# A change to a kernel

A Trainium2 kernel in raw Bass. Each change is traced through the code before it is run; then its result is given, and at the end why.

## The inputs

From the reference program:

~~~python
kernel_name = 'mk_flamingo_gated_d2_seqx_r8_74a391'
~~~

The reference program's inputs, by name, type and shape:

~~~text
x: float32 [8, 128, 128]
ctx_1024: float32 [8, 120, 128]
g_xattn: float32 [2]
g_ffn: float32 [2]
L0_xattn_ln_gamma: float32 [128]
L0_xattn_ln_beta: float32 [128]
L0_xattn_w_q: float32 [128, 1024]
L0_xattn_w_kv: float32 [128, 2048]
L0_xattn_w_out: float32 [1024, 128]
L0_xattn_b_out: float32 [128]
L0_xattn_gate: float32 [1]
L0_ffn_gate_w: float32 [128, 8]
L0_ffn_gate_b: float32 [8]
L0_ffn_w1: float32 [8, 128, 256]
L0_ffn_b1: float32 [8, 256]
L0_ffn_w2: float32 [8, 256, 128]
L0_ffn_b2: float32 [8, 128]
L1_xattn_Wq: float32 [128, 128]
L1_xattn_bq: float32 [128]
L1_xattn_Wk: float32 [128, 128]
L1_xattn_bk: float32 [128]
L1_xattn_Wv: float32 [128, 128]
L1_xattn_bv: float32 [128]
L1_ffn_Wr1: float32 [128, 32]
L1_ffn_br1: float32 [32]
L1_ffn_Wr2: float32 [32, 8]
L1_ffn_br2: float32 [8]
L1_ffn_Ws1: float32 [128, 512]
L1_ffn_bs1: float32 [512]
L1_ffn_Ws2: float32 [512, 128]
L1_ffn_bs2: float32 [128]
L1_ffn_We1: float32 [8, 128, 512]
L1_ffn_be1: float32 [8, 512]
L1_ffn_We2: float32 [8, 512, 128]
L1_ffn_be2: float32 [8, 128]
~~~

## The kernel

This version passes the check below. Parts that the changes do not touch are left out, as marked.

~~~python
import concourse.bass as bass
from concourse import mybir
from contextlib import ExitStack
F32 = mybir.dt.float32
F32R = mybir.dt.float32r
U32 = mybir.dt.uint32
ALU = mybir.AluOpType
ACT = mybir.ActivationFunctionType
AX = mybir.AxisListType.X
BANKS = 8
EPS = 1e-5
CUR=[None]; REC=[]
def _m(nc,dst,l,r,**k):
    REC.extend([CUR[0]]); return nc.tensor.matmul(dst,l,r,**k)
def _t(nc,*a,**k):
    REC.append(CUR[0]); return nc.tensor.transpose(*a,**k)
def flamingo_kernel(nc: bass.Bass, t, out: bass.AP):
    B, TOK, C = t["x"].shape
    SK = t["ctx_1024"].shape[1]
    INNER = t["L0_xattn_w_q"].shape[1]
    DH = 64
    H = INNER // DH
    CH = INNER // 128
    N = B * TOK
    HALF = N // 2
    HB = B // 2
    KHALF = HB * SK
    SCALE0 = float(DH) ** -0.5
    SCALE1 = float(C) ** -0.5
    E = t["L0_ffn_w1"].shape[0]
    HID0 = t["L0_ffn_w1"].shape[2]
    HC0 = HID0 // 128
    HID1 = t["L1_ffn_We1"].shape[2]
    HC1 = HID1 // 128
    R1 = t["L1_ffn_Wr1"].shape[1]
    HG = 4
    GROUPS = H // HG
    STEPS = B * GROUPS
    LT, LPV, LY = 3, 4, 7
    X0, X0N = "x", "x normed"
    schedule = []
    def expert_units(n, p):
        count = E if n == 1 else E + 1
        return [(n, p, (e if n == 1 else (e - 1) % count)) for e in range(count)]
    def route_items(n, p):
        return [("logits", n, p), ("top", n, p), ("weights", n, p), ("wT", n, p), ("b2", n, p)]
    def norm_items(n, p):
        return [("stats", n, p), ("xhat", n, p), ("xT", n, p)]
    units = expert_units(1, 0) + expert_units(1, 1) + expert_units(3, 0) + expert_units(3, 1)
    unit_at = {unit: u for u, unit in enumerate(units)}
    chunks_of = {1: HC0, 3: HC1}
    def add_units(mine, between):
        rest = list(between)
        def some():
            if rest:
                schedule.extend(rest.pop(0))
        for n, p, e in mine:
            u = unit_at[(n, p, e)]
            schedule.extend(("up", n, p, e, c) for c in range(chunks_of[n]))
            some()
            if u:
                schedule.append(("down", *units[u - 1]))
            some()
        return rest
    def one_by_one(items):
        return [[item] for item in items]
    schedule += [("ctxT", 0), ("split", "w_v", 0), ("split", "w_v", 1), ("ctxT", 1)]
    schedule += [("v0", 0, 0), ("v0", 0, 1), ("stats", X0, 0), ("v0", 1, 0), ("v0", 1, 1)]
    schedule += [("split", "w_k", 0), ("xhat", X0, 0), ("stats", X0, 1), ("v0", 2, 0), ("v0", 2, 1)]
    schedule += [("stats", X0N, 0), ("split", "w_k", 1), ("xhat", X0, 1), ("v0", 3, 0), ("v0", 3, 1)]
    schedule += [("cols",), ("xhat", X0N, 0), ("stats", X0N, 1), ("v0", 4, 0), ("v0", 4, 1)]
    schedule += [("split", "w_q", 0), ("xhat", X0N, 1), ("split", "w_q", 1)]
    schedule += [("v0", b, p) for b in range(5, B) for p in range(2)]
    for c in range(CH):
        schedule += [("k0", c, p) for p in range(2)]
        schedule += {3: [("xT", 0, 0)], 4: [("xT", 0, 1)], 5: [("xbias", 0)]}.get(c, [])
    for c in range(CH):
        schedule += [("q0", c, p) for p in range(2)]
        if c == CH - 2:
            schedule.append(("attend", 0))
    beside = norm_items(1, 0) + route_items(1, 0)
    first_done = HB * GROUPS - 1 + LY + 1
    tail = expert_units(1, 0)[:3]
    for i in range(1, STEPS + LY):
        schedule.append(("attend", i))
        if i in (6, 8, 10, 12):
            schedule.append(("split", "w1", (i - 6) // 2))
        if i >= first_done and beside:
            schedule.append(beside.pop(0))
        if i > STEPS and i % 2 == 0:
            add_units([tail.pop(0)], [])
    n_tail = 3 - len(tail)
    rest = add_units(expert_units(1, 0)[n_tail:], one_by_one(
        norm_items(1, 1) + route_items(1, 1) + [("k1", 0), ("v1", 0), ("k1", 1), ("v1", 1)]))
    attend1 = {p: norm_items(2, p) + [("q1", p), ("s1", p), ("pT1", p), ("o1", p)] for p in range(2)}
    into_ff1 = {p: norm_items(3, p) + [("xbias", 3, p), ("r1", p)] + route_items(3, p) for p in range(2)}
    splits = [("split", "we1", e) for e in [E, *range(E)]]
    chain = rest + [[], []] + one_by_one(attend1[0] + into_ff1[0])
    rest = add_units(expert_units(1, 1), [splits[k:k + 1] + items for k, items in enumerate(chain)])
    rest = add_units(expert_units(3, 0), rest + one_by_one(attend1[1] + into_ff1[1]))
    add_units(expert_units(3, 1), rest)
    schedule.append(("down", *units[-1]))
    def by_scalar(item):
        if item[0] == "v0":
            return item[2] == 1 or item[1] <= 4
        return item[2] == 1
    fill_at = {}
    fills_of_bank = [0] * BANKS
    def plan(key, bank):
        fill_at[key] = (bank, fills_of_bank[bank])
        fills_of_bank[bank] += 1
    FILLS = ("ctxT", "cols", "v0", "k0", "xT", "q0", "logits", "wT", "b2", "k1", "v1", "q1", "s1", "pT1", "o1",
             "r1", "up")
    turn = 0
    for item in schedule:
        if item[0] in FILLS:
            plan(item, turn % 6)
            turn += 1
        elif item[0] == "down":
            plan(item, 6 + unit_at[item[1:]] % 2)
        elif item[0] == "attend":
            i = item[1]
            if i < STEPS:
                plan(("s0", i), i % 2)
            if 0 <= i - LT < STEPS:
                plan(("pT0", i - LT), 2 + i % 2)
            if 0 <= i - LPV < STEPS and (i - LPV) % 2:
                plan(("o0", i - LPV), 4 + (i - LPV) // 2 % 2)
            if 0 <= i - LY < STEPS and (i - LY) % GROUPS == GROUPS - 1:
                plan(("y0", (i - LY) // GROUPS), 6 + (i - LY) // GROUPS % 2)
    with ExitStack() as ctx:
        def sb(name, shape, dt=F32):
            return ctx.enter_context(nc.sbuf_tensor(f"{name}_sb", shape, dt))
        def sem(name):
            return ctx.enter_context(nc.semaphore(name))
        bank = [ctx.enter_context(nc.psum_tensor(f"bank{i}", [128, 512], F32)) for i in range(BANKS)]
        bank_full = [sem(f"bank_full{i}") for i in range(BANKS)]
        bank_read = [sem(f"bank_read{i}") for i in range(BANKS)]
        def ps(key):
            return bank[fill_at[key][0]]
        def full(key):
            return bank_full[fill_at[key][0]]
        def read(key):
            return bank_read[fill_at[key][0]]
        def wait_full(eng, key):
            b, n = fill_at[key]
            eng.wait_ge(bank_full[b], n + 1)
        def wait_read(eng, key):
            b, n = fill_at[key]
            eng.wait_ge(bank_read[b], n + 1)
        def open_bank(eng, key):
            b, n = fill_at[key]
            if n:
                eng.wait_ge(bank_read[b], n)
            return bank[b]
        x = sb("x", [128, B, C])
        ctx_tok = sb("ctx_tok", [SK, B, C])
        ctxT = sb("ctxT", [C, B * SK])
        xnT_hi, xnT_lo = sb("xnT_hi", [C, N], F32R), sb("xnT_lo", [C, N], F32R)
        xhat = sb("xhat", [128, B, C])
        xnT = sb("xnT", [C, N])
        w_q = sb("w_q", [C, INNER])
        w_kv = sb("w_kv", [C, 2 * INNER])
        w_out = sb("w_out", [128, CH, C])
# ... lines 165 to 174 left out
        ROW_G = ROW_BS1 + HC1
        ROWS = ROW_G + 5
# ... lines 177 to 189 left out
        minus_half = sb("minus_half", [128, B])
        stats = sb("stats", [128, B, 6])
        mv = sb("mv", [128, B, 2])
        veps = sb("veps", [128, B])
        rstd = sb("rstd", [128, B])
        logits = sb("logits", [128, B, E])
        probs = sb("probs", [128, B, E])
        small = sb("small", [128, B])
        small2 = sb("small2", [128, B])
        psum1 = sb("psum1", [128, B])
        top = sb("top", [128, B, 8])
        top_at = sb("top_at", [128, B, 8], U32)
        top_atf = sb("top_atf", [128, B, 8])
# ... lines 203 to 206 left out
        with ExitStack() as turn1:
            def sb1(name, shape, dt=F32):
                return turn1.enter_context(nc.sbuf_tensor(f"{name}_sb", shape, dt))
# ... lines 210 to 231 left out
        v1 = sb("v1", [SK, B, C])
        p1 = sb("p1", [128, B, SK])
        pT1 = sb("pT1", [SK, B, 128])
        r1T = sb("r1T", [R1, N])
        oT = w_kv[:, :].rearrange("p (r c q) -> p r c q", r=2, q=128)
        pT0_in_w_q = w_q[0:SK, :].rearrange("p (r h q) -> p r h q", r=2, q=128)
        pT0 = [pT0_own[:, 0], pT0_own[:, 1], pT0_in_w_q[:, 0], pT0_in_w_q[:, 1]]
        split_turn = {0: 0, 1: 2, 3: 4}
        parts = {
            "w_v": (w_kv[:, INNER:], w_v_hi[:], w_v_lo[:]),
            "w_k": (w_kv[:, 0:INNER], w_k_hi[:], w_k_lo[:]),
            "w_q": (w_q[:], w_q_hi[:], w_q_lo[:]),
            "w1": tuple(w[:].rearrange("p e h -> p (e h)") for w in (w1, w1_hi, w1_lo)),
            "we1": tuple(w[:].rearrange("p e h -> p (e h)") for w in (we1, we1_hi, we1_lo)),
        }
        loaded = {}
        for name in ("ctx", "x", "w_v", "w_k", "w_q", "w_out", "cols", "w1", "w2", "we1", "we2", "wqkv1",
                     "router", "rows", "gates"):
            loaded[name] = sem(f"loaded_{name}")
# ... lines 251 to 271 left out
        router_exp = sem("router_exp")
        weights_ready = sem("weights_ready")
        stored = sem("stored")
        def half_of(p):
            return slice(HB * p, HB * (p + 1))
        def bcast_rows(src, rows):
            return src.rearrange("(a n) -> a n", a=1).partition_broadcast(rows)
        block = ctx.enter_context(nc.Block())
        LOAD_COUNT = {"cols": 8, "rows": 5, "gates": 3, "router": 5, "wqkv1": 3, "we1": 2, "we2": 2}
        def wait_loaded(eng, name):
            eng.wait_ge(loaded[name], 16 * LOAD_COUNT.get(name, 1))
        row = lambda v: v.rearrange("(a n) -> a n", a=1)
        @block.sync
        def _(sp):
            def load(dst, src, name):
                sp.dma_start(dst, src).then_inc(loaded[name], 16)
            load(ctx_tok[:], t["ctx_1024"].rearrange("b s c -> s b c"), "ctx")
            load(x[:], t["x"].rearrange("b s c -> s b c"), "x")
            load(w_kv[:, INNER:], t["L0_xattn_w_kv"][:, INNER:], "w_v")
            load(w_kv[:, 0:INNER], t["L0_xattn_w_kv"][:, 0:INNER], "w_k")
            load(w_q[:], t["L0_xattn_w_q"], "w_q")
            sp.wait_ge(zeroed, 1)
            load(col_rows[ROW_B1:ROW_BE1, :], t["L0_ffn_b1"].rearrange("e (k p) -> (e k) p", p=128), "cols")
            load(col_rows[ROW_BE1:ROW_BS1, :], t["L1_ffn_be1"].rearrange("e (k p) -> (e k) p", p=128), "cols")
            load(col_rows[ROW_BS1:ROW_G, :], t["L1_ffn_bs1"].rearrange("(k p) -> k p", p=128), "cols")
            load(col_rows[GAMMA:GAMMA + 1, :], row(t["L0_xattn_ln_gamma"]), "cols")
            load(col_rows[BETA:BETA + 1, :], row(t["L0_xattn_ln_beta"]), "cols")
            load(col_rows[BQ:BQ + 1, :], row(t["L1_xattn_bq"]), "cols")
            load(col_rows[BK:BK + 1, :], row(t["L1_xattn_bk"]), "cols")
            load(col_rows[BR1:BR1 + 1, 0:R1], row(t["L1_ffn_br1"]), "cols")
            load(gates[:, 0:2], bcast_rows(t["g_xattn"], 128), "gates")
            load(gates[:, 2:4], bcast_rows(t["g_ffn"], 128), "gates")
            load(gates[:, 4:5], bcast_rows(t["L0_xattn_gate"], 128), "gates")
            load(w_out[:], t["L0_xattn_w_out"].rearrange("(k p) c -> p k c", p=128), "w_out")
            load(w1[:], t["L0_ffn_w1"].rearrange("e c h -> c e h"), "w1")
            load(w2[:], t["L0_ffn_w2"].rearrange("e (k p) c -> p e k c", p=128), "w2")
            load(we2[:, 0:E], t["L1_ffn_We2"].rearrange("e (k p) c -> p e k c", p=128), "we2")
            load(we2[:, E], t["L1_ffn_Ws2"].rearrange("(k p) c -> p k c", p=128), "we2")
            wait_full(sp, ("s0", STEPS - 1))
            wait_full(sp, ("o0", STEPS - 1))
            load(we1[:, 0:E, :], t["L1_ffn_We1"].rearrange("e c h -> c e h"), "we1")
            load(we1[:, E, :], t["L1_ffn_Ws1"], "we1")
            wait_read(sp, ("down", *expert_units(3, 0)[-1]))
            sp.dma_start(out[0:HB].rearrange("b s c -> s b c"), x[:, 0:HB, :]).then_inc(stored, 16)
            for i in range(HB):
                sp.wait_ge(x_ready, i + 1)
                sp.dma_start(out[HB + i], x[:, HB + i, :]).then_inc(stored, 16)
            sp.wait_ge(stored, 16 * (1 + HB))
        @block.gpsimd
        def _(pool):
            nc.gpsimd.memset(col_rows[:], 0.0).then_inc(zeroed, 1)
            nc.gpsimd.memset(ident[:], 0.0).then_inc(pool_chain, 1)
            pool.wait_ge(pool_chain, 1)
            nc.gpsimd.affine_select(out=ident[:], in_=ident[:], compare_op=ALU.not_equal, fill=1.0,
                                    base=0, pattern=[[-1, 128]], channel_multiplier=1).then_inc(ident_ready, 1)
            nc.gpsimd.memset(minus_half[:], -0.5).then_inc(consts_ready, 1)
            for e in range(E):
                nc.gpsimd.memset(iota_e[:, e:e + 1], float(e)).then_inc(consts_ready, 1)
            pool.wait_ge(consts_ready, E + 1)
            def load(dst, src, name):
                pool.dma_start(dst, src).then_inc(loaded[name], 16)
            late = [
                (b_out_row[:], bcast_rows(t["L0_xattn_b_out"], 128), "rows"),
                (bv_row[:], bcast_rows(t["L1_xattn_bv"], SK), "rows"),
                (bs2_row[:], bcast_rows(t["L1_ffn_bs2"], 128), "rows"),
                (gate_b_row[:], bcast_rows(t["L0_ffn_gate_b"], 128), "rows"),
                (br2_row[:], bcast_rows(t["L1_ffn_br2"], 128), "rows"),
                (gate_w[:], t["L0_ffn_gate_w"], "router"),
                (wr1[:], t["L1_ffn_Wr1"], "router"),
                (wr2[:], t["L1_ffn_Wr2"], "router"),
                (b2_0[:], t["L0_ffn_b2"], "router"),
                (b2_1[:], t["L1_ffn_be2"], "router"),
                (wqkv1[:, 0], t["L1_xattn_Wq"], "wqkv1"),
                (wqkv1[:, 1], t["L1_xattn_Wk"], "wqkv1"),
                (wqkv1[:, 2], t["L1_xattn_Wv"], "wqkv1"),
            ]
            norms = splits = 0
            for item in schedule:
                if item[0] == "split":
                    splits += 1
                    if item[1] != "w_v":
                        raw, hi, lo = parts[item[1]]
                        at = slice(512 * item[2], 512 * (item[2] + 1))
                        pool.wait_ge(hi_ready, splits)
                        nc.gpsimd.tensor_tensor(lo[:, at], raw[:, at], hi[:, at].bitcast(F32), ALU.subtract) \
                            .then_inc(lo_ready_pool, 1)
                elif item[0] == "attend" and 0 <= item[1] - 1 < STEPS:
                    j = item[1] - 1
                    pool.wait_ge(recip_ready, j + 1)
                    nc.gpsimd.tensor_tensor(p0[:, j % 4], p0[:, j % 4], recip0[:, j % 2, :].unsqueeze(2)
                                            .broadcast_to([128, HG, SK]), ALU.mult).then_inc(probs_ready, 1)
                elif item[0] == "stats":
                    p = item[2]
                    bs = slice(HB * p, HB * (p + 1))
                    norms += 1
                    pool.wait_ge(var_ready, norms)
                    nc.gpsimd.tensor_tensor(rstd[:, bs], veps[:, bs], minus_half[:, bs], ALU.pow) \
                        .then_inc(rstd_ready, 1)
                    if norms == 4:
                        for dst, src, name in late:
                            load(dst, src, name)
        @block.scalar
        def _(act):
            def copy_out(key, dst, src):
                wait_full(act, key)
                nc.scalar.copy(dst, src).then_inc(read(key), 1)
            shifted = 0
            gates_done = False
            for item in schedule:
                kind = item[0]
                if kind == "split":
                    name, i = item[1:]
                    raw, hi, lo = parts[name]
                    at = slice(512 * i, 512 * (i + 1))
                    wait_loaded(act, name)
                    nc.scalar.copy(hi[:, at], raw[:, at]).then_inc(hi_ready, 1)
                elif kind == "v0" and by_scalar(item):
                    _, b, p = item
                    copy_out(item, v0[:, b, H // 2 * p:H // 2 * (p + 1), 0:DH],
                             ps(item)[0:SK, :].rearrange("p (h d) -> p h d", d=DH))
                elif kind == "k0" and item[2] == 1:
                    if not gates_done:
                        gates_done = True
                        wait_loaded(act, "gates")
                        nc.scalar.activation(tanhs[:], gates[:], ACT.Tanh).then_inc(tanh_ready, 1)
                    copy_out(item, kT[:, item[1], KHALF:2 * KHALF], ps(item)[:, 0:KHALF])
                elif kind == "q0" and item[2] == 1:
                    copy_out(item, qT[:, item[1], HALF:N], ps(item)[:, :])
                elif kind == "attend":
                    i = item[1]
                    j = i - LT
                    if 0 <= j < STEPS:
                        if j >= 4:
                            wait_full(act, ("o0", (j - 4) | 1))
                        copy_out(("pT0", j), pT0[j % 4],
                                 ps(("pT0", j))[0:SK, :].rearrange("p (h q) -> p h q", h=HG))
                    j = i - LPV
                    if 0 <= j < STEPS and j % 2:
                        b, half = j // GROUPS, (j % GROUPS) // 2
                        if b >= 2:
# ... lines 412 to 414 left out
                    if i < STEPS:
                        wait_read(act, ("s0", i))
                        nc.scalar.activation(p0[:, i % 4], p0[:, i % 4], ACT.Exp, scale=SCALE0) \
                            .then_inc(exps0_ready, 1)
                elif kind == "logits":
                    bs = half_of(item[2])
                    shifted += 1
                    act.wait_ge(router_in, shifted)
                    nc.scalar.activation(probs[:, bs], logits[:, bs], ACT.Exp).then_inc(router_exp, 1)
                elif kind == "top" and item[1] == 3:
                    bs = half_of(item[2])
                    shifted += 1
                    act.wait_ge(router_in, shifted)
                    nc.scalar.activation(small[:, bs], small2[:, bs], ACT.Exp, scale=0.5).then_inc(router_exp, 1)
                elif kind == "s1":
                    wait_read(act, item)
                    for b in range(HB * item[1], HB * (item[1] + 1)):
                        nc.scalar.activation(p1[:, b, :], p1[:, b, :], ACT.Exp, scale=SCALE1,
                                             accum_out=psum1[:, b:b + 1]).then_inc(probs1_ready, 1)
                elif kind == "pT1":
                    copy_out(item, pT1[:, half_of(item[1]), :],
                             ps(item)[0:SK, :].rearrange("p (b q) -> p b q", q=128))
                elif kind == "r1":
                    p = item[1]
                    wait_full(act, item)
                    nc.scalar.activation(r1T[:, HALF * p:HALF * (p + 1)], ps(item)[0:R1, :], ACT.Relu,
                                         bias=cols[0:R1, BR1:BR1 + 1]).then_inc(read(item), 1)
                elif kind == "up":
# ... lines 443 to 447 left out
                    if n == 1:
                        col = ROW_B1 + e * HC0 + c
                    else:
                        col = (ROW_BE1 + e * HC1 if e < E else ROW_BS1) + c
                    nc.scalar.activation(hT[:, u % 2, c, :], ps(item)[:, :], ACT.Relu if n == 1 else ACT.Silu,
                                         bias=cols[:, col:col + 1]).then_inc(read(item), 1)
        @block.vector
        def _(dve):
            chain = [0]
            def link(ins):
                chain[0] += 1
                ins.then_inc(dve_chain, 1)
                dve.wait_ge(dve_chain, chain[0])
            def copy_out(key, dst, src):
                wait_full(dve, key)
                nc.vector.tensor_copy(dst, src).then_inc(read(key), 1)
            def split_two(raw, hi, lo, signal):
                link(nc.vector.tensor_copy(hi, raw))
                nc.vector.tensor_tensor(lo, raw, hi.bitcast(F32), ALU.subtract).then_inc(signal, 1)
            def attend(i):
                if i < STEPS:
                    key = ("s0", i)
                    s = ps(key)[:, 0:HG * SK].rearrange("p (h k) -> p h k", h=HG)
                    wait_full(dve, key)
                    link(nc.vector.tensor_reduce(negmax[:, i % 2, :], s, AX, ALU.max))
                    if i >= 4:
                        wait_full(dve, ("pT0", i - 4))
                    nc.vector.tensor_tensor(p0[:, i % 4], s, negmax[:, i % 2, :].unsqueeze(2)
                                            .broadcast_to([128, HG, SK]), ALU.subtract).then_inc(read(key), 1)
                j = i - 1
                if 0 <= j < STEPS:
                    dve.wait_ge(exps0_ready, j + 1)
                    link(nc.vector.tensor_reduce(sum0[:, j % 2, :], p0[:, j % 4], AX, ALU.add))
                    if j >= 2:
                        dve.wait_ge(probs_ready, j - 1)
                    nc.vector.reciprocal(recip0[:, j % 2, :], sum0[:, j % 2, :]).then_inc(recip_ready, 1)
                j = i - LY
                if 0 <= j < STEPS and j % GROUPS == GROUPS - 1:
                    b = j // GROUPS
                    key = ("y0", b)
                    wait_full(dve, key)
                    nc.vector.scalar_tensor_tensor(out=x[:, b, :], in0=ps(key)[:, 0:C], scalar=gA[:, 0:1],
                                                   in1=x[:, b, :], op0=ALU.mult, op1=ALU.add) \
                        .then_inc(read(key), 1)
                    wait_read(dve, key)
            norms = 0
            exps = 0
            probs1 = 0
            splits = 0
            for item in schedule:
                kind = item[0]
                if kind == "ctxT":
                    at = slice(KHALF * item[1], KHALF * (item[1] + 1))
                    copy_out(item, ctxT[:, at], ps(item)[:, 0:KHALF])
                    wait_read(dve, item)
                    split_two(ctxT[:, at], ctxT_hi[:, at], ctxT_lo[:, at], ctx_split)
                    if item[1] == 1:
                        wait_loaded(dve, "x")
                elif kind == "split":
                    splits += 1
                    if item[1] == "w_v":
                        raw, hi, lo = parts[item[1]]
                        at = slice(512 * item[2], 512 * (item[2] + 1))
                        dve.wait_ge(hi_ready, splits)
                        nc.vector.tensor_tensor(lo[:, at], raw[:, at], hi[:, at].bitcast(F32), ALU.subtract) \
                            .then_inc(lo_ready_dve, 1)
                elif kind == "cols":
                    copy_out(item, cols[:], ps(item)[:, 0:ROWS])
                elif kind == "v0" and not by_scalar(item):
                    _, b, p = item
                    copy_out(item, v0[:, b, H // 2 * p:H // 2 * (p + 1), 0:DH],
                             ps(item)[0:SK, :].rearrange("p (h d) -> p h d", d=DH))
                elif kind == "k0" and item[2] == 0:
                    copy_out(item, kT[:, item[1], 0:KHALF], ps(item)[:, 0:KHALF])
                elif kind == "q0" and item[2] == 0:
                    copy_out(item, qT[:, item[1], 0:HALF], ps(item)[:, :])
                elif kind == "stats":
                    _, n, p = item
                    src = xhat if n == X0N else x
                    bs = half_of(p)
                    for b in range(bs.start, bs.stop):
                        last = nc.vector.bn_stats(stats[:, b, :], src[:, b, :])
                    link(last)
                    for b in range(bs.start, bs.stop):
                        last = nc.vector.bn_aggr(mv[:, b, :], stats[:, b, :])
                    link(last)
                    nc.vector.tensor_scalar(veps[:, bs], mv[:, bs, 1], EPS, None, ALU.add).then_inc(var_ready, 1)
                elif kind == "xhat":
                    _, n, p = item
                    src = xhat if n == X0N else x
                    norms += 1
                    dve.wait_ge(rstd_ready, norms)
                    for b in range(HB * p, HB * (p + 1)):
                        last = nc.vector.tensor_scalar(xhat[:, b, :], src[:, b, :], mv[:, b, 0:1],
                                                       rstd[:, b:b + 1], ALU.subtract, ALU.mult)
                    if n == X0:
                        link(last)
                    else:
                        last.then_inc(xhat_ready, 1)
                elif kind == "xT":
                    _, n, p = item
                    dst = xnT[:, HALF * p:HALF * (p + 1)]
                    wait_full(dve, item)
                    if n == 0:
                        wait_read(dve, ("cols",))
                        nc.vector.tensor_scalar(dst, ps(item)[:, :], cols[:, GAMMA:GAMMA + 1],
                                                cols[:, BETA:BETA + 1], ALU.mult, ALU.add).then_inc(read(item), 1)
                    else:
                        nc.vector.tensor_copy(dst, ps(item)[:, :]).then_inc(read(item), 1)
                    if n in split_turn:
                        wait_read(dve, item)
                        at = slice(HALF * p, HALF * (p + 1))
                        split_two(dst, xnT_hi[:, at], xnT_lo[:, at], x_split)
                elif kind == "xbias":
                    if item[1] == 0:
                        dve.wait_ge(tanh_ready, 1)
                        link(nc.vector.tensor_tensor(gA[:], tanhs[:, 0:1], tanhs[:, 4:5], ALU.mult))
                        wait_loaded(dve, "rows")
                        bias, gate, bs = b_out_row, gA[:, 0:1], slice(0, B)
                    else:
                        bias, gate, bs = bs2_row, tanhs[:, 3:4], half_of(item[2])
                    link(nc.vector.scalar_tensor_tensor(
                        out=x[:, bs], in0=bias[:].unsqueeze(1).broadcast_to([128, bs.stop - bs.start, C]),
                        scalar=gate, in1=x[:, bs], op0=ALU.mult, op1=ALU.add))
                elif kind == "attend":
                    attend(item[1])
                elif kind == "logits":
                    _, n, p = item
                    bs = half_of(p)
                    lg = ps(item)[:, 0:HB * E].rearrange("p (b e) -> p b e", e=E)
                    bias = (gate_b_row if n == 1 else br2_row)[:].unsqueeze(1).broadcast_to([128, HB, E])
                    wait_full(dve, item)
                    nc.vector.tensor_tensor(logits[:, bs], lg, bias, ALU.add).then_inc(read(item), 1)
                    wait_read(dve, item)
                    link(nc.vector.tensor_reduce(small[:, bs], logits[:, bs], AX, ALU.max))
                    nc.vector.tensor_tensor(logits[:, bs], logits[:, bs],
                                            small[:, bs].unsqueeze(2).broadcast_to([128, HB, E]),
                                            ALU.subtract).then_inc(router_in, 1)
                elif kind == "top":
                    _, n, p = item
                    bs = half_of(p)
# ... lines 589 to 593 left out
                                                 small2[:, bs].unsqueeze(2).broadcast_to([128, HB, E]), ALU.mult))
                    for b in range(bs.start, bs.stop):
                        last = nc.vector.max(top[:, b, :], probs[:, b, :])
                    link(last)
                    for b in range(bs.start, bs.stop):
                        last = nc.vector.max_index(top_at[:, b, :], top[:, b, :], probs[:, b, :])
                    link(last)
                    if n == 3:
                        nc.vector.tensor_tensor(small2[:, bs], top[:, bs, 1], top[:, bs, 0], ALU.subtract) \
                            .then_inc(router_in, 1)
                elif kind == "weights":
                    _, n, p = item
                    bs = half_of(p)
                    link(nc.vector.tensor_copy(top_atf[:, bs], top_at[:, bs]))
                    for k in range(2):
                        last = nc.vector.tensor_tensor(
                            hot[:, k, bs], top_atf[:, bs, k:k + 1].broadcast_to([128, HB, E]),
                            iota_e[:].unsqueeze(1).broadcast_to([128, HB, E]), ALU.is_equal)
                    link(last)
                    if n == 3:
                        exps += 1
                        dve.wait_ge(router_exp, exps)
                        link(nc.vector.tensor_scalar(small2[:, bs], small[:, bs], 1.0, None, ALU.add))
                        link(nc.vector.reciprocal(topw[:, bs, 0], small2[:, bs]))
                        link(nc.vector.tensor_tensor(topw[:, bs, 1], topw[:, bs, 0], small[:, bs], ALU.mult))
                    tw = topw if n == 3 else top
                    for k in range(2):
                        last = nc.vector.tensor_tensor(hot[:, k, bs], hot[:, k, bs],
                                                       tw[:, bs, k:k + 1].broadcast_to([128, HB, E]), ALU.mult)
                    link(last)
                    link(nc.vector.tensor_tensor(wts[:, bs], hot[:, 0, bs], hot[:, 1, bs], ALU.add))
                    gate = tanhs[:, 2:3] if n == 1 else tanhs[:, 3:4]
                    nc.vector.tensor_scalar(wts[:, bs], wts[:, bs], gate, None, ALU.mult).then_inc(weights_ready, 1)
                elif kind == "wT":
                    p = item[2]
                    copy_out(item, wtsT[:, HALF * p:HALF * (p + 1)], ps(item)[0:E, :])
                elif kind == "b2":
                    xs = x[:, half_of(item[2]), :].rearrange("p b c -> p (b c)")
                    wait_full(dve, item)
                    nc.vector.tensor_tensor(xs, ps(item)[:, :], xs, ALU.add).then_inc(read(item), 1)
                    wait_read(dve, item)
                elif kind == "k1":
                    p = item[1]
                    wait_full(dve, item)
                    nc.vector.tensor_scalar(k1T[:, KHALF * p:KHALF * (p + 1)], ps(item)[:, 0:KHALF],
                                            cols[:, BK:BK + 1], None, ALU.add).then_inc(read(item), 1)
                elif kind == "v1":
                    wait_full(dve, item)
                    nc.vector.tensor_tensor(v1[:, half_of(item[1]), :],
                                            ps(item)[0:SK, :].rearrange("p (b c) -> p b c", c=C),
                                            bv_row[:].unsqueeze(1).broadcast_to([SK, HB, C]), ALU.add) \
                        .then_inc(read(item), 1)
                elif kind == "q1":
                    p = item[1]
                    wait_full(dve, item)
                    nc.vector.tensor_scalar(q1T[:, HALF * p:HALF * (p + 1)], ps(item)[:, :],
                                            cols[:, BQ:BQ + 1], None, ALU.add).then_inc(read(item), 1)
                elif kind == "s1":
                    bs = half_of(item[1])
                    s = ps(item)[:, 0:KHALF].rearrange("p (b k) -> p b k", b=HB)
                    wait_full(dve, item)
                    link(nc.vector.tensor_reduce(small[:, bs], s, AX, ALU.max))
                    nc.vector.tensor_tensor(p1[:, bs, :], s, small[:, bs].unsqueeze(2)
                                            .broadcast_to([128, HB, SK]), ALU.subtract).then_inc(read(item), 1)
                elif kind == "o1":
                    bs = half_of(item[1])
                    probs1 += HB
# ... lines 661 to 663 left out
                    wait_full(dve, item)
                    for i, b in enumerate(range(bs.start, bs.stop)):
                        last = nc.vector.scalar_tensor_tensor(out=x[:, b, :], in0=ps(item)[:, C * i:C * (i + 1)],
                                                              scalar=small[:, b:b + 1], in1=x[:, b, :],
# ... lines 668 to 670 left out
                elif kind == "down":
                    _, n, p, e = item
                    final = item[1:] == units[-1]
                    wait_full(dve, item)
                    for i, b in enumerate(range(HB * p, HB * (p + 1))):
                        w = wts[:, b, e:e + 1] if e < E else tanhs[:, 3:4]
                        last = nc.vector.scalar_tensor_tensor(out=x[:, b, :], in0=ps(item)[:, C * i:C * (i + 1)],
                                                              scalar=w, in1=x[:, b, :], op0=ALU.mult, op1=ALU.add)
# ... lines 679 to 684 left out
        def _(pe):
            def attend(i):
                if i < STEPS:
# ... lines 688 to 691 left out
                    for j in range(HG):
# ... lines 693 to 698 left out
                        last = _m(nc, dst[:, SK * j:SK * (j + 1)], qT[r0:r0 + DH, c, 128 * b:128 * (b + 1)],
                                                kT[r0:r0 + DH, c, SK * b:SK * (b + 1)], start=True, stop=True)
                    last.then_inc(full(key), 1)
                m = i - LT
# ... lines 703 to 709 left out
                m = i - LPV
                if 0 <= m < STEPS and m % 2:
                    key = ("o0", m); CUR[0]=key
                    b, half = m // GROUPS, (m % GROUPS) // 2
# ... lines 714 to 719 left out
                    for j in range(HG):
                        for odd in range(2):
                            last = _m(nc, dst[DH * odd:DH * (odd + 1), 128 * j:128 * (j + 1)],
                                                    v0[:, b, 2 * (half * HG + j) + odd, :],
                                                    pT0[(m - 1 + odd) % 4][:, j, :], start=True, stop=True)
                    last.then_inc(full(key), 1)
                m = i - LY
                if 0 <= m < STEPS and m % GROUPS == GROUPS - 1:
                    b = m // GROUPS
                    key = ("y0", b); CUR[0]=key
# ... lines 730 to 739 left out
            def first(name):
                if name not in seen:
                    seen.add(name)
                    wait_loaded(pe, name)
            def product(dst, lhsT, rhs, cols_l, cols_r):
                (lh, ll), (rh, rl) = lhsT, rhs
                _m(nc, dst, lh[:, cols_l], rl[:, cols_r], start=True, stop=False)
                _m(nc, dst, lh[:, cols_l], rh[:, cols_r], start=False, stop=False)
                return _m(nc, dst, ll[:, cols_l], rh[:, cols_r], start=False, stop=True)
            ctx_parts = (ctxT_hi, ctxT_lo)
            xn_parts = (xnT_hi, xnT_lo)
            xhats = weight_sets = 0
            probs1 = 0
            pe.wait_ge(ident_ready, 1)
            for item in schedule:
# ... lines 755 to 803 left out
                elif kind == "logits":
                    _, n, p = item
                    first("router")
                    wait_read(pe, ("xT", n, p) if n == 1 else ("r1", p))
                    src, w = (xnT, gate_w) if n == 1 else (r1T, wr2)
                    for i in range(HB):
# ... lines 810 to 812 left out
                elif kind == "wT":
                    p = item[2]
                    weight_sets += 1
                    pe.wait_ge(weights_ready, weight_sets)
                    for i in range(HB):
                        last = _t(nc, dst[0:E, 128 * i:128 * (i + 1)], wts[:, HB * p + i, :], ident[:])
                elif kind == "b2":
                    _, n, p = item
                    wait_read(pe, ("wT", n, p))
                    for i in range(HB):
                        b = HB * p + i
# ... lines 824 to 836 left out
                elif kind == "q1":
                    p = item[1]
                    wait_read(pe, ("xT", 2, p))
                    last = _m(nc, dst[:, :], wqkv1[:, 0, :], xnT[:, HALF * p:HALF * (p + 1)],
                                            start=True, stop=True)
                elif kind == "s1":
                    p = item[1]
                    wait_read(pe, ("q1", p))
                    wait_read(pe, ("k1", p))
                    for i in range(HB):
                        b = HB * p + i
# ... lines 848 to 855 left out
                elif kind == "o1":
                    p = item[1]
                    wait_read(pe, ("pT1", p))
                    wait_read(pe, ("v1", p))
                    for i in range(HB):
                        b = HB * p + i
                        last = _m(nc, dst[:, C * i:C * (i + 1)], pT1[:, b, :], v1[:, b, :],
                                                start=True, stop=True)
                elif kind == "r1":
                    p = item[1]
                    first("router")
                    wait_read(pe, ("xT", 3, p))
                    last = _m(nc, dst[0:R1, :], wr1[:], xnT[:, HALF * p:HALF * (p + 1)],
                                            start=True, stop=True)
# ... lines 870 to 893 left out
_OUT = ((8, 128, 128), "float32")
def kernel(**inputs):
# ... lines 896 to 901 left out
    for name, value in inputs.items():
        a = _np.ascontiguousarray(value)
        arrays[f"in_{name}"] = a
        tensors[name] = nc.dram_tensor(f"in_{name}", a.shape, _mybir.dt.from_np(a.dtype),
                                       kind="ExternalInput").ap()
    out = nc.dram_tensor("out_0", _OUT[0], _mybir.dt.from_np(_np.dtype(_OUT[1])), kind="ExternalOutput").ap()
# ... lines 908 to 911 left out
~~~

## The check

Each version is built for the chip and then run in the instruction-level simulator with its race detector on. The run must end, and the outputs must be finite and agree with the reference within bounds. A version can fail by a data race, a semaphore race, a deadlock, NaN or inf, wrong values, a read of memory that it has not written, or a refusal by the build. The simulator fills memory that was never written with NaN and refuses most reads of bytes that still belong to an earlier tile.

## Change 1, to the kernel above

~~~diff
--- before.py
+++ after.py
@@ -36,6 +36,7 @@
     HG = 4
     GROUPS = H // HG
     STEPS = B * GROUPS
+    G2, G3 = ("xhat",), ("xhat", "weights")
     LT, LPV, LY = 3, 4, 7
     X0, X0N = "x", "x normed"
     schedule = []
@@ -73,36 +74,42 @@
     schedule += [("v0", b, p) for b in range(5, B) for p in range(2)]
     for c in range(CH):
         schedule += [("k0", c, p) for p in range(2)]
-        schedule += {3: [("xT", 0, 0)], 4: [("xT", 0, 1)], 5: [("xbias", 0)]}.get(c, [])
+        schedule += {3: [("xT", 0, 0)], 4: [("xT", 0, 1)]}.get(c, [])
     for c in range(CH):
         schedule += [("q0", c, p) for p in range(2)]
         if c == CH - 2:
             schedule.append(("attend", 0))
-    beside = norm_items(1, 0) + route_items(1, 0)
+    spaced = {k: item for k, item in zip((0, 1, 3, 5, 6, 8, 10, 11), norm_items(1, 0) + route_items(1, 0))}
     first_done = HB * GROUPS - 1 + LY + 1
     tail = expert_units(1, 0)[:3]
     for i in range(1, STEPS + LY):
         schedule.append(("attend", i))
+        if i == 2:
+            schedule.append(("xbias", 0))
         if i in (6, 8, 10, 12):
             schedule.append(("split", "w1", (i - 6) // 2))
-        if i >= first_done and beside:
-            schedule.append(beside.pop(0))
+        if i - first_done in spaced:
+            schedule.append(spaced[i - first_done])
         if i > STEPS and i % 2 == 0:
             add_units([tail.pop(0)], [])
     n_tail = 3 - len(tail)
+    def with_gaps(items, after):
+        return [part for item in items for part in ([[item], []] if item[0] in after else [[item]])]
     rest = add_units(expert_units(1, 0)[n_tail:], one_by_one(
-        norm_items(1, 1) + route_items(1, 1) + [("k1", 0), ("v1", 0), ("k1", 1), ("v1", 1)]))
-    attend1 = {p: norm_items(2, p) + [("q1", p), ("s1", p), ("pT1", p), ("o1", p)] for p in range(2)}
-    into_ff1 = {p: norm_items(3, p) + [("xbias", 3, p), ("r1", p)] + route_items(3, p) for p in range(2)}
+        [("stats", 1, 1), ("xhat", 1, 1), ("k1", 0), ("xT", 1, 1), ("logits", 1, 1), ("top", 1, 1), ("v1", 0),
+         ("weights", 1, 1), ("k1", 1), ("v1", 1), ("wT", 1, 1), ("b2", 1, 1)]))
+    attend1 = {p: with_gaps(norm_items(2, p) + [("q1", p), ("s1", p), ("pT1", p), ("o1", p)], G2) for p in range(2)}
+    into_ff1 = {p: with_gaps(norm_items(3, p) + [("xbias", 3, p), ("r1", p)] + route_items(3, p), G3)
+                for p in range(2)}
     splits = [("split", "we1", e) for e in [E, *range(E)]]
-    chain = rest + [[], []] + one_by_one(attend1[0] + into_ff1[0])
+    chain = rest + [[], []] + attend1[0] + into_ff1[0]
     rest = add_units(expert_units(1, 1), [splits[k:k + 1] + items for k, items in enumerate(chain)])
-    rest = add_units(expert_units(3, 0), rest + one_by_one(attend1[1] + into_ff1[1]))
+    rest = add_units(expert_units(3, 0), rest + attend1[1] + into_ff1[1])
     add_units(expert_units(3, 1), rest)
     schedule.append(("down", *units[-1]))
     def by_scalar(item):
         if item[0] == "v0":
-            return item[2] == 1 or item[1] <= 4
+            return True
         return item[2] == 1
     fill_at = {}
     fills_of_bank = [0] * BANKS
@@ -355,11 +362,16 @@
                         pool.wait_ge(hi_ready, splits)
                         nc.gpsimd.tensor_tensor(lo[:, at], raw[:, at], hi[:, at].bitcast(F32), ALU.subtract) \
                             .then_inc(lo_ready_pool, 1)
+                    if item == ("split", "w_q", 1):
+                        for load_args in late[:5]:
+                            load(*load_args)
                 elif item[0] == "attend" and 0 <= item[1] - 1 < STEPS:
                     j = item[1] - 1
                     pool.wait_ge(recip_ready, j + 1)
                     nc.gpsimd.tensor_tensor(p0[:, j % 4], p0[:, j % 4], recip0[:, j % 2, :].unsqueeze(2)
                                             .broadcast_to([128, HG, SK]), ALU.mult).then_inc(probs_ready, 1)
+                    if 8 <= j < len(late) + 3:
+                        load(*late[j - 3])
                 elif item[0] == "stats":
                     p = item[2]
                     bs = slice(HB * p, HB * (p + 1))
@@ -367,9 +379,6 @@
                     pool.wait_ge(var_ready, norms)
                     nc.gpsimd.tensor_tensor(rstd[:, bs], veps[:, bs], minus_half[:, bs], ALU.pow) \
                         .then_inc(rstd_ready, 1)
-                    if norms == 4:
-                        for dst, src, name in late:
-                            load(dst, src, name)
         @block.scalar
         def _(act):
             def copy_out(key, dst, src):
@@ -494,6 +503,7 @@
             exps = 0
             probs1 = 0
             splits = 0
+            weight_sets = 0
             for item in schedule:
                 kind = item[0]
                 if kind == "ctxT":
@@ -624,6 +634,8 @@
                     link(nc.vector.tensor_tensor(wts[:, bs], hot[:, 0, bs], hot[:, 1, bs], ALU.add))
                     gate = tanhs[:, 2:3] if n == 1 else tanhs[:, 3:4]
                     nc.vector.tensor_scalar(wts[:, bs], wts[:, bs], gate, None, ALU.mult).then_inc(weights_ready, 1)
+                    weight_sets += 1
+                    dve.wait_ge(weights_ready, weight_sets)
                 elif kind == "wT":
                     p = item[2]
                     copy_out(item, wtsT[:, HALF * p:HALF * (p + 1)], ps(item)[0:E, :])
~~~

### Trace

1. Diff hunks in order.
   - G2 and G3 name the item kinds after which an empty slot is put.
   - ("xbias", 0) moves from the k0 loop to after ("attend", 2); it touches x, gA, and `loaded["rows"]`.
   - `spaced` puts the eight items of half 0 at fixed distances from `first_done`.
   - The half-1 list is reordered, with k1 and v1 mixed in.
   - attend1 and into_ff1 gain empty slots, so the lists consumed by `add_units` change length.
   - `by_scalar` sends every v0 copy to the scalar engine.
   - Late loads move: five after ("split", "w_q", 1), the rest one per attend.
   - DVE waits for its own `weights_ready`.

2. Sizes. `_OUT` gives B=8, TOK=128, C=128, so N=1024, HALF=512, HB=4. w_k is split in two pieces of 512, so INNER=1024, H=16, CH=8, GROUPS=4, STEPS=32. we1 is split in E+1 pieces of 512, so HID1=512 and HC1=4. w1 is split in four pieces, so E*HID0=2048.

3. Which E? E=4 would leave one unit after the tail in the passing code, hence two slots. xT(1,1) is the third item there and would follow up(1,1,0), the stall pattern examined in step 9, so E=4 contradicts a passing base. E=16 needs, per partition: we1 with hi and lo 104,448 bytes; we2 34,816; w1 with hi and lo 24,576; w2 8,192; hT 16,384; x, xhat, xnT and its hi and lo 20,480; w_q, w_kv, w_out 16,384. The sum is 225,280 bytes, against about 208 KiB (212,992) usable per partition in the Trainium skill's SBUF page. E=8 with HID0=256, HC0=2 is what remains.

4. xbias. DVE waits for `tanh_ready` (raised by ACT at the first k0 with p=1) and for the five "rows" loads. Pool issues those after ("split", "w_q", 1), which precedes all k0 items and needs nothing from attend. gA is first read in y0 at i=10; xbias is at i=2 on the same engine and each of its writes passes through `link`. x is not read between the last X0 xhat and y0. Closed by `link` and `wait_loaded(dve, "rows")`.

5. Late loads. `8 <= j < len(late) + 3` with 13 entries gives j=8..15, late[5]..late[12]: five router and three wqkv1, as LOAD_COUNT says. All are issued before attend 23, and router is first needed at i=28. No entry is missing or doubled.

6. v0 on ACT. The copy keeps `read(key)` and one increment per fill, so bank_read counts are unchanged. Source is PSUM, destination SBUF, legal for ScalarE. The PE waits before o0 are left out; the printed mechanism is keyed by fill, not by engine.

7. `spaced`: first_done = 4*4-1+7+1 = 23. Items land at i=23 stats, 24 xhat, 26 xT, 28 logits, 29 top, 31 weights, 33 wT, 34 b2. The loop ends at i=38. The tail adds units at i=34, 36, 38, so n_tail=3. up(1,0,0) at 34 follows xT at 26; down(1,0,0) at 36 follows weights at 31. y0 for b=3 is at i=22, before stats. This holds.

8. Slots after the tail. `add_units` calls `some()` twice per unit, after that unit's up items. Units (1,0) left: 5, so 10 slots for 12 items. xT(1,1) is item 3, weights(1,1) item 8; rest is [wT(1,1)], [b2(1,1)]. The chain is 2 + 2 empty + attend1[0] + into_ff1[0].
   attend1: stats, xhat, gap, xT, q1, s1, pT1, o1 = 8.
   into_ff1: stats, xhat, gap, xT, xbias, r1, logits, top, weights, gap, wT, b2 = 12.
   The chain has 24 entries. Units (1,1) give 16 slots, indices 0..15. Index 12 is stats(3,0), 13 xhat, 14 gap, 15 xT(3,0). Thus xT(3,0) takes the very last slot before up(3,0,...), and just fits. The nine we1 splits sit at indices 0..8. Eight entries are left over.

9. Units (3,0): E+1=9 units, 18 slots. Leftover: slot 0 xbias, 1 r1, 2 logits, 3 top, 4 weights, 5 gap, 6 wT, 7 b2. The shared expert's down is between slots 2 and 3 and uses tanhs; down(3,0,0) is right after slot 4, and the added `dve.wait_ge(weights_ready, weight_sets)` orders its read of wts. attend1[1] takes slots 8..15. into_ff1[1] then has slots 16 and 17: stats(3,1) and xhat(3,1). Ten entries remain: gap, xT(3,1), xbias, r1, logits, top, weights, gap, wT, b2.
   Does up(3,1,E,0) then come before xT(3,1)? `schedule.extend(("up", n, p, e, c) ...)` is run before the first `some()`. So four up items come first, then the gap, then down(3,0,7), then xT(3,1). Yes.

10. Recheck with the old lists: chain 2+2+7+10=21, leftover 5; in units (3,0) 5+7=12, so stats 12, xhat 13, xT(3,1) 14 of 18. The old order put xT first; the three gaps for half 0 plus two gaps ahead of xT in half 1 move it from slot 14 to slot 19, past 17.

11. What does PE do at up(3,1,8,0)? Its lines are left out. `split_turn = {0: 0, 1: 2, 3: 4}` with `split_two(dst, ..., x_split)` numbers the six splits, and xnT_hi/xnT_lo half 1 for n=3 is produced only by the sixth. The consumer must wait for it, likely by `x_split` at 6. DVE raises the sixth only after `wait_full(dve, item)` on xT(3,1), which PE fills later in its own program order. PE is stopped at the up item, so that fill is never issued. ACT stops at the same up, DVE at down(3,0,7) or xT, and SP never sees the last store.

12. Without such a wait, up would use the half-1 activations of n=1, giving wrong values. But the numbering of the splits exists to be waited on, and the passing code needs it for its own ordering of DVE splits against PE.

13. Other late items: weights(3,1) now falls at slot 6 of units (3,1), so down(3,1,0) after slot 4 would also read wts too early. This is met later than the stall.

14. Weighing: steps 4 to 7 close. Step 9's order is fixed by list lengths, on every schedule, so the stall of PE at up(3,1,8,0) is expected first. The forecast is a deadlock; the open point is the unseen form of up's wait.

Verdict before the run: it deadlocks (chance of passing: 6 in 100).

### Result

The version deadlocked.

~~~text
DeadlockException: Deadlock detected!
simulate(): machine quiescent with 10 timeline(s) still parked — deadlock:
  Core 0: PE waits for DVE, DVE waits for PE.
  Core 0: PE is stuck at I-3812 (EventSemaphore, just before kernel.py:14): x_split (Sem148) is 5 and must be >= 6. DVE I-1804 (TensorTensor, kernel.py:475) would add 1, but comes 7 instructions after I-1794, where DVE is stuck.
  Core 0: DVE is stuck at I-1794 (TensorScalarPtr, kernel.py:689): bank_full6 (Sem106) is 16 and must be >= 17. PE I-3854 (Matmult, kernel.py:14) would add 1, but comes 33 instructions after I-3812, where PE is stuck; 4 more instructions would add to it.
  Core 0: ACT is stuck at I-770 (Activation, kernel.py:461): bank_full4 (Sem104) is 32 and must be >= 33. PE I-3815 (Matmult, kernel.py:14) would add 1, but comes 3 instructions after I-3812, where PE is stuck; 6 more instructions would add to it.
  Core 0: PL is stuck at I-4277 (EventSemaphore, just after kernel.py:380): barrier_Pool_Activation_PE_DVE_SP_gather (Sem96) is 0 and must be >= 4. ACT I-4268 (Drain, just after kernel.py:461) would add 1, but comes 77 instructions after I-770, where ACT is stuck; 3 more instructi
~~~

## Trying a fix

Steps 9 to 11 found this. PE at I-3812 needs `x_split` 6 and has 5; DVE at I-1794 needs `bank_full6` 17, which is four even-b y0 fills plus the thirteenth even unit, 24: down(3,0,7). ACT waits for `bank_full4` 33. A repair must bring xT(3,1) from slot 19 to 17 and weights(3,1) to slot 4; removing the two older blanks does both.

~~~diff
--- before.py
+++ after.py
@@ -103,5 +103,5 @@
                 for p in range(2)}
     splits = [("split", "we1", e) for e in [E, *range(E)]]
-    chain = rest + [[], []] + attend1[0] + into_ff1[0]
+    chain = rest + attend1[0] + into_ff1[0]
     rest = add_units(expert_units(1, 1), [splits[k:k + 1] + items for k, items in enumerate(chain)])
     rest = add_units(expert_units(3, 0), rest + attend1[1] + into_ff1[1])
~~~

The chain falls to 22 entries, six are left over, and xT(3,1) takes slot 17 of 18, before up(3,1,8,0). Then weights(3,1) takes slot 4, just ahead of down(3,1,0). Every new gap stays. stats(2,0) moves to slot 2 of units (1,1), still after down(1,0,7) and b2(1,1). The margin is zero, and the ordering at the end of a down is in left-out lines, but later downs likely rely on it too. Chance of passing: 88 in 100.

The patched version passed the check.

The run confirms the new order. The patched version was not run on a chip. The patch cures the fault and keeps each new gap, giving up only the two older empty slots, so half 0's later items also come two slots earlier. No spare slot is left for `("xT", 3, 1)` or `("weights", 3, 1)`. The forecast's "later downs likely rely on it too" is a guess at left-out lines; the pass does not test it alone.

## Why change 1 failed

The rule is from the code: PE, ACT, DVE and Pool each walk `schedule` in order, and `add_units` emits a unit's "up" items before its first slot. The producer of a split must therefore fall in a slot before the first up that waits for it. Before the change `("xT", 3, 1)` sat at slot 14 of 0 to 17, so three slots of slack protected it. A chip would hang as well, since these waits are in the program.

The trace in hindsight. The forecast was right. Steps 9 and 10 decided it. One number is false: step 8's "xT(1,1) is item 3"; in the new list it is the fourth, after `("k1", 0)`, in the count that makes weights(1,1) item 8. Nothing rested on it.

Step 11 inferred the unseen wait of up, and the message settles it in favour of `x_split`. Step 3's choice of E=8 rested on partly unseen allocations; the fill count of bank 6 agrees with it. Step 13's second fault, down(3,1,0) before weights(3,1), was not reached in the failing run. In the patched version weights(3,1) falls at slot 4, ahead of that down.

To carry over. When spacers are added to a work list that is dealt into a fixed number of slots, recount where each producer lands and check that it still precedes the first item of the next phase that waits for it on the same in-order engine.
